# A change to a kernel

A Trainium2 kernel in raw Bass. Each change is traced through the code before it is run; then its result is given, and at the end why.

## The inputs

The reference program's inputs, by name, type and shape:

~~~text
x: float32 [3125, 256]
src: int32 [50000]
dst: int32 [50000]
edge_weight: float32 [50000]
L0_gnn_W: float32 [4, 256, 64]
L0_gnn_a_src: float32 [4, 64, 1]
L0_gnn_a_dst: float32 [4, 64, 1]
L0_mix_W_qkv: float32 [256, 384]
L0_mix_W_out: float32 [128, 256]
L0_mix_b_out: float32 [256]
L0_ffn_attention_mask: float32 [8, 1, 1, 128]
L0_ffn_wr: float32 [256, 1]
L0_ffn_br: float32 [1]
L0_ffn_w1: float32 [256, 1024]
L0_ffn_b1: float32 [1024]
L0_ffn_w2: float32 [1024, 256]
L0_ffn_b2: float32 [256]
~~~

## The kernel

This version passes the check below. Parts that the changes do not touch are left out, as marked.

~~~python
from contextlib import ExitStack
import numpy as np
import concourse.bass as bass
from concourse import mybir
P = 128
F32 = mybir.dt.float32
BF16 = mybir.dt.bfloat16
I32 = mybir.dt.int32
U16 = mybir.dt.uint16
ALU = mybir.AluOpType
ACT = mybir.ActivationFunctionType
AX = mybir.AxisListType
HEADS, OUT_F = 4, 64
MIX_HEADS, DIM_HEAD = 4, 32
NEG_SLOPE, LN_EPS, DEN_EPS = 0.2, 1e-5, 1e-10
LOWEST = -3.0e38
TILES = 4
RING = 4
LISTS = 8
BODY = 5
def gps_layer(nc, x_in, src_in, dst_in, ew_in, gw_in, gas_in, gad_in, wqkv_in, wout_in, bout_in,
              wr_in, br_in, w1_in, b1_in, w2_in, b2_in, out):
    N, D = x_in.shape
    E = src_in.shape[0]
    NB = -(-N // P)
    REST = N - (NB - 1) * P
    HF = HEADS * OUT_F
    ROW = HF + HEADS
    QK = MIX_HEADS * DIM_HEAD
    ADV = HEADS + QK
    HW = ROW + ADV
    FF = w1_in.shape[1]
    FC = FF // P
    KC = D // P
    GE = TILES * P
    NG = -(-E // GE)
    EREST = E - (NG - 1) * GE
    PAD = GE - EREST
    PREST = EREST // TILES
    LOOPS = NG // LISTS
    KSEL = max(1, int(0.5 * N))
    KK = KSEL - 1 if KSEL > 1 else 1
    assert EREST % TILES == 0 and D == HF == 256 and NB % BODY == 0 and QK == P
    htab = nc.dram_tensor("htab", (NB * P, ROW), F32, kind="Internal").ap()
    dstu_d = nc.dram_tensor("dstu_d", (NG, GE), U16, kind="Internal").ap()
    dstm_d = nc.dram_tensor("dstm_d", (NG * GE,), I32, kind="Internal").ap()
    meta_d = nc.dram_tensor("meta_d", (NG, 3), I32, kind="Internal").ap()
    low_d = nc.dram_tensor("low_d", (NG, 1), I32, kind="Internal").ap()
    w_d = nc.dram_tensor("w_d", (NB, P), F32, kind="Internal").ap()
    with ExitStack() as ctx:
        def sb(name, shape, dt=F32):
            return ctx.enter_context(nc.sbuf_tensor(name, shape, dt))
        def sem(name):
            return ctx.enter_context(nc.semaphore(name))
        ps = ctx.enter_context(nc.psum_tensor("ps", [P, 8, 512], F32))
        x = sb("x", [P, NB, D])
        acc = sb("acc", [P, NB, ROW])
# ... lines 58 to 66 left out
        b2b = sb("b2b", [P, D])
# ... lines 68 to 71 left out
        stats = sb("stats", [P, BODY, 6])
        mv = sb("mv", [P, NB, 2])
# ... lines 74 to 103 left out
        G = sb("G", [P, RING, TILES, ROW])
        free = G[:, :, :, :].rearrange("p q k c -> p (q k c)")
        aprod = free[:, 0:2 * KC * HF].rearrange("p (s c n) -> p s c n", s=2, c=KC)
        gsc = free[:, 0:BODY * D].rearrange("p (j n) -> p j n", j=BODY)
        ob = free[:, (BODY + 2) * D:(BODY + 6) * D].rearrange("p (j n) -> p j n", j=4)
# ... lines 109 to 128 left out
        rden = sb("rden", [P, 2, NB, HEADS])
# ... lines 130 to 136 left out
        cnt = sb("cnt", [P, NB, 3])
        mw = sb("mw", [P, NB])
        rank = sb("rank", [P, NB])
        wrow = kq[:, 0, :]
        junk = kq[:, 1, :]
        wtT = sb("wtT", [NB, P])
        S = {}
        for name in ("constants_ready y_weighted gelu_table masks_ready k_padding_zero wqkv_loaded "
                     "block_iota_ready kmax_of_batch sp_go gp_go dve_go act_go deviation_ready b_out_loaded "
                     "w_loaded late_weights_loaded a_loaded w_times_a w_a_ready stats_ready mean_var_ready "
                     "rstd_ready xn_ready xn_turned xnT_ready h_projected rows_staged attn_dst_v_taken "
                     "kq_projected kq_taken b_out_added dst_loaded table_steps tables_stored ranges_loaded "
                     "last_dst_loaded padding_loaded attn_dst_split kmax_steps k_exp ksum_steps ek_turned "
                     "ek_taken context_summed context_taken c2_multiplied c2_taken mix_multiplied mix_added "
                     "edge_max logit_sum logit_leaky logit_weighted max_turned running_max max_spread "
                     "max_copied exp_ready messages_ready columns_last columns_block attn_dst_last "
                     "attn_dst_block onehot_last onehot_block summed_last summed_block added_last added_block "
                     "added_first sums_split factor_last factor_block factor_first max_kept_first "
                     "max_kept_last max_kept_block final_factors denominator_steps x1_steps weight_ready "
                     "weights_turned weights_taken weights_stored weights_spread counted rank_steps xn2_added "
                     "xn2_ready xn2_turned xn2T_ready hidden_ready gelu_ready y_ready y_taken out_staged "
                     "split_steps acc_zeroed").split():
            S[name] = sem("s_" + name)
        s_x = [sem(f"ld_x{i}") for i in range(NB // BODY)]
        s_tab = [sem(f"s_tab{i}") for i in range(BODY)]
        s_list = [sem(f"s_list{i}") for i in range(LISTS)]
        s_g = [sem(f"gathered{i}") for i in range(RING)]
        s_out = [sem(f"s_out{i}") for i in range(4)]
        FIRST_BATCHES = ((0, 1), (1, BODY - 1))
        TURN_BANKS, MIX_BANKS = (3, 4, 6), (3, 4, 6, 7)
        WT_AT = 6
        DLP = 12
        block = ctx.enter_context(nc.Block())
        def groups(step, peeled=True):
            def run(eng):
                for q in range(LISTS if peeled else 0):
                    step(q, q)
                with eng.Fori(1, LOOPS - 1):
                    for q in range(LISTS):
                        step(None, q)
                for g in range((LOOPS - 1) * LISTS, NG):
                    step(g, g % LISTS)
            return run
        numbers = iter(range(1000))
        def registers(eng, *values):
            made = []
            for v in values:
                made.append(eng.alloc_register(name=f"r{next(numbers)}"))
                eng.reg_mov(made[-1], v)
            return made
        def load_ranges(eng, regs, cursor, slot):
            eng.load([r for k in range(2) for r in regs[slot + k]], meta[0:1, bass.ds(eng.snap(cursor, min_val=0, max_val=NG // 2 - 1) * 6, 6)])
            eng.reg_add(cursor, cursor, 1)
        def blocks_of(eng, regs, slot):
            return tuple(eng.snap(r, min_val=0, max_val=NB - 1) for r in regs[slot])
        @block.sync
        def _(sp):
            with nc.allow_non_contiguous_dma(reason="weights, edge columns"):
                full = (NG - 1) * GE
                def load_tokens(i):
                    lo = i * BODY
                    if i < NB // BODY - 1:
                        sp.dma_start(x[:, lo:lo + BODY, :], x_in[lo * P:(lo + BODY) * P, :].rearrange("(b p) c -> p b c", p=P)).then_inc(s_x[i], 16)
                    else:
                        sp.dma_start(x[:, lo:NB - 1, :], x_in[lo * P:(NB - 1) * P, :].rearrange("(b p) c -> p b c", p=P)).then_inc(s_x[i], 16)
                        sp.wait_ge(S["constants_ready"], 1)
                        sp.dma_start(x[0:REST, NB - 1, :], x_in[(NB - 1) * P:N, :]).then_inc(s_x[i], 16)
# ... lines 204 to 207 left out
                for which, array in enumerate((gas_in, gad_in)):
                    sp.dma_start(avec[:, which, :], array.rearrange("(a h) o b -> a (h o b)", a=1).to_broadcast([P, HF])).then_inc(S["a_loaded"], 16)
                for kc in range(KC):
                    sp.dma_start(wbig[:, kc, HW - QK:HW], wqkv_in[kc * P:(kc + 1) * P, 2 * QK:3 * QK]).then_inc(S["wqkv_loaded"], 16)
                    sp.dma_start(wqk[:, kc, :], wqkv_in[kc * P:(kc + 1) * P, 0:2 * QK]).then_inc(S["wqkv_loaded"], 16)
                load_tokens(1)
                sp.dma_start(boutb[:, :], bout_in.rearrange("(a d) -> a d", a=1).to_broadcast([P, D])).then_inc(S["b_out_loaded"], 16)
                sp.dma_start(dl[0:NG - 1, :], dst_in[0:full].rearrange("(g j) -> g j", j=GE)).then_inc(S["dst_loaded"], 16)
                sp.dma_start(dl[NG - 1:NG, 0:EREST], dst_in[full:E].rearrange("(g j) -> g j", g=1)).then_inc(S["dst_loaded"], 16)
# ... lines 217 to 227 left out
                sp.dma_start(meta[:, :], meta_d.rearrange("(a g) c -> a (g c)", a=1)).then_inc(S["ranges_loaded"], 16)
                sp.dma_start(low[:, :], low_d.rearrange("(a g) c -> a (g c)", a=1).to_broadcast([P, NG])).then_inc(S["ranges_loaded"], 16)
                sp.wait_ge(S["tables_stored"], 80)
                sp.dma_start(dlast[0:PREST, :], dst_in[full:E].rearrange("(p k) -> p k", k=TILES)).then_inc(S["last_dst_loaded"], 16)
                def store_rows(t):
                    sp.wait_ge(S["rows_staged"], t + 1)
                    sp.dma_start(htab[t * P:(t + 1) * P, :], hst[:, t % BODY, :]).then_inc(s_tab[t % BODY], 16)
                m, row = registers(sp, 4, 0)
                def step(g, q):
# ... lines 237 to 241 left out
                    last = g == NG - 1
                    sp.dma_start(dstb[:, q, :], dstu_d[bass.ds(r, 1), :].to_broadcast([P, GE])).then_inc(s_list[q], 16)
                    sp.dma_start(dmr[:, q, :], dstm_d[bass.ds(r * GE, GE)].rearrange("(p k) -> p k", k=TILES)).then_inc(s_list[q], 16)
                    for tile, array in ((srcr, src_in), (wtr, ew_in), (dcr, dst_in)):
# ... lines 246 to 251 left out
                loads = [(wout[:, :], wout_in),
                         (b2b[:, :], b2_in.rearrange("(a d) -> a d", a=1).to_broadcast([P, D])),
                         (wrb[:, :], wr_in.rearrange("d (a b) -> a (d b)", a=1).to_broadcast([P, D])),
                         (brb[:, :], br_in.rearrange("(a b) -> a b", a=1).to_broadcast([P, 1])),
                         (b1r[:, :], b1_in.rearrange("(c k) -> c k", k=P))]
                loads += [(w1[:, c, :], w1_in[c * P:(c + 1) * P, :]) for c in range(KC)]
                loads += [(w2[:, c:c + 4, :], w2_in[c * P:(c + 4) * P, :].rearrange("(c k) f -> k c f", k=P)) for c in range(0, FC, 4)]
                for t in range(NB):
                    store_rows(t)
                    if 2 <= t < 2 + len(loads):
                        sp.dma_start(loads[t - 2][0], loads[t - 2][1]).then_inc(S["late_weights_loaded"], 16)
                    if NB - LISTS - 2 <= t < NB - 2:
                        step(t - (NB - LISTS - 2), t - (NB - LISTS - 2))
                groups(step, peeled=False)(sp)
                sp.wait_ge(S["weights_taken"], 1)
                sp.dma_start(w_d[:, :], wtT[:, :]).then_inc(S["weights_stored"], 16)
                sp.wait_ge(S["weights_stored"], 16)
                sp.dma_start(wrow, w_d.rearrange("(a b) p -> a (b p)", a=1).to_broadcast([P, NB * P])).then_inc(S["weights_spread"], 16)
                for t in range(NB):
                    rows = P if t < NB - 1 else REST
                    sp.wait_ge(S["out_staged"], t + 1)
                    sp.dma_start(out[t * P:t * P + rows, :], ob[0:rows, t % 4, :]).then_inc(s_out[t % 4], 16)
                for k in range(4):
                    sp.wait_ge(s_out[k], 16 * len(range(k, NB, 4)))
        @block.gpsimd
        def _(gp):
            gp.memset(x[:, NB - 1, :], 0.0).then_inc(S["constants_ready"], 1)
            gp.memset(dlast[:, :], -1).then_inc(S["constants_ready"], 1)
            gp.memset(neg1[:, :], -1).then_inc(S["constants_ready"], 1)
            gp.iota(iota[:, :], [[1, P]], base=0, channel_multiplier=0, allow_small_or_imprecise_dtypes=True).then_inc(S["constants_ready"], 1)
            gp.iota(part[:, :], [[0, 1]], base=0, channel_multiplier=1, allow_small_or_imprecise_dtypes=True).then_inc(S["constants_ready"], 1)
            gp.iota(nodeid[:, :], [[P, NB]], base=0, channel_multiplier=1, allow_small_or_imprecise_dtypes=True).then_inc(S["constants_ready"], 1)
            gp.iota(blkbase[:, :], [[P, NB]], base=0, channel_multiplier=0, allow_small_or_imprecise_dtypes=True).then_inc(S["constants_ready"], 1)
            gp.memset(eps[:, :], LN_EPS).then_inc(S["constants_ready"], 1)
            gp.memset(ones[:, :], 1.0).then_inc(S["constants_ready"], 1)
            gp.memset(zrow[:, :], 0.0).then_inc(S["constants_ready"], 1)
            gp.memset(et[:, :, :], LOWEST).then_inc(S["constants_ready"], 1)
            gp.memset(Rlast[:, :], LOWEST).then_inc(S["constants_ready"], 1)
            gp.memset(fsc[:, :], 0.0).then_inc(S["constants_ready"], 1)
            gp.memset(ctxT[:, :], 0.0).then_inc(S["constants_ready"], 1)
            gp.memset(acc[:, :, :], 0.0).then_inc(S["acc_zeroed"], 1)
            for name, c in dict(attn_dst_last=1, logit_sum=1, logit_leaky=1, logit_weighted=1, edge_max=1, max_turned=2, running_max=2,
                                exp_ready=3, max_spread=3, max_copied=3, messages_ready=3, onehot_last=3, summed_last=4, factor_last=4,
                                max_kept_last=4, added_last=5, columns_block=1, attn_dst_block=1, onehot_block=1, summed_block=1,
                                added_block=1, factor_block=1, max_kept_block=1, added_first=1, factor_first=1, max_kept_first=1,
                                sums_split=2).items():
                gp.sem_inc(S[name], c)
            gp.wait_ge(S["b_out_loaded"], 16)
            for t in range(NB):
                if t == NB - BODY:
                    gp.wait_ge(S["tables_stored"], 80)
                    gp.tensor_tensor(iotab, iota[:, :].unsqueeze(1).to_broadcast([P, NB, P]), blkbase[:, :].unsqueeze(2).to_broadcast([P, NB, P]), ALU.add).then_inc(S["block_iota_ready"], 1)
                gp.wait_ge(S["xn_ready"], t + 1)
                gp.tensor_tensor(x[:, t, :], x[:, t, :], boutb[:, :], ALU.add).then_inc(S["b_out_added"], 1)
            for j in range(BODY):
                gp.wait_ge(s_tab[j], 16 * (NB // BODY))
            n, lists = registers(gp, 4, 0)
            def step(g, q):
                if q == 0:
                    gp.reg_add(lists, lists, 16 * 5)
                if g == NG - 1:
                    gp.wait_ge(S["padding_loaded"], 48)
                gp.wait_ge(s_list[q], lists)
                gp.sem_inc(S["gp_go"], 1)
                if g is None or g >= RING:
                    gp.wait_ge(S["messages_ready"], n)
                    gp.sem_inc(S["gp_go"], 1)
                    gp.reg_add(n, n, 1)
                for k in range(TILES):
                    gp.indirect_dma_start(G[:, q % RING, k, :], None, htab, bass.IndirectOffsetOnAxis(ap=srcr[:, q, k:k + 1], axis=0)).then_inc(s_g[q % RING], 16)
            groups(step)(gp)
            for t in range(NB):
                gp.wait_ge(S["xn2_ready"], t + 1)
                gp.tensor_tensor(x[:, t, :], x[:, t, :], acc[:, t, 0:D], ALU.add).then_inc(S["xn2_added"], 1)
            for t in range(NB):
                gp.wait_ge(S["y_taken"], t + 1)
                gp.wait_ge(S["xn2_added"], t + 1)
                gp.wait_ge(S["rank_steps"], 2 * t + 2)
                if t >= 4:
                    gp.wait_ge(s_out[t % 4], 16 * (t // 4))
                gp.tensor_scalar(ob[:, t % 4, :], acc[:, t, 0:D], mw[:, t:t + 1], None, ALU.mult).then_inc(S["y_weighted"], 1)
                gp.wait_ge(S["y_weighted"], t + 1)
                gp.tensor_tensor(ob[:, t % 4, :], ob[:, t % 4, :], x[:, t, :], ALU.add).then_inc(S["out_staged"], 1)
        @block.tensor
        def _(pe):
            pe.wait_ge(S["constants_ready"], 15)
            def project(t):
                b = t % 2
                if t == 0:
                    pe.wait_ge(S["w_loaded"], 32)
                    pe.wait_ge(S["wqkv_loaded"], 64)
                    pe.wait_ge(S["w_a_ready"], 1)
                pe.wait_ge(S["xnT_ready"], t + 1)
                if t >= 2:
                    pe.wait_ge(S["attn_dst_v_taken"], t - 1)
                for kc in range(KC):
                    m = pe.matmul(ps[:, 2 + b, 0:HW], xnT[:, t % BODY, kc, :], wbig[:, kc, :], start=(kc == 0), stop=(kc == KC - 1))
                m.then_inc(S["h_projected"], 1)
# ... lines 350 to 373 left out
            def add_dst(p, b, columns):
                for k in range(TILES):
                    for j in range(3):
                        m = pe.matmul(ps[:, p, 4 * k:4 * k + 4], ohT[:, columns, k:GE:TILES], ad3[:, bass.ds(b, 1), j, :].rearrange("p a h -> p (a h)"),
                                      start=False, stop=False, skip_group_check=True)
                return m
            def expand(q, ready):
                first, _, last = blocks_of(pe, regs, q)
                p = q % 2
                pe.matmul(ps[:, p, 0:16], zrow[:, 0:P], zrow[:, 0:16], start=True, stop=False, skip_group_check=True)
                with pe.If(first < last):
                    with pe.Fori(first, last) as b:
                        pe.reg_add(expanded, expanded, 1)
                        pe.wait_ge(S["columns_block"], expanded)
                        add_dst(p, b, 1).then_inc(S["attn_dst_block"], 1)
                pe.wait_ge(S["columns_last"], ready)
                add_dst(p, last, 0).then_inc(S["attn_dst_last"], 1)
            def turn(q, ready):
                pe.wait_ge(S["edge_max"], ready)
                pe.transpose(ps[0:1, 2, 0:P], rm[:, q % 2:q % 2 + 1], ident[:, :]).then_inc(S["max_turned"], 1)
            def spread(q, ready):
                pe.wait_ge(S["running_max"], ready)
                if ready is n:
                    pe.wait_ge(S["exp_ready"], n)
                pe.matmul(ps[:, 5, 0:1], ones[:, :], rg[:, q % 2:q % 2 + 1], start=True, stop=True).then_inc(S["max_spread"], 1)
            def add_messages(p, tiles=range(TILES)):
                for k in tiles:
                    m = pe.matmul(ps[:, 3 + p, 0:ROW], oh[:, p, k, :], msg[:, p, k, :], start=(k == 0), stop=(k == TILES - 1))
                return m
# ... lines 403 to 421 left out
            for t in range(NB + 2):
# ... lines 423 to 433 left out
                if t >= 2:
                    u = t - 2
                    pe.wait_ge(S["ek_taken"], u + 1)
                    pe.matmul(ps[:, 7, 0:P], adv[:, u, HEADS:ADV], ekt[:, u % BODY, :], start=(u == 0), stop=(u == NB - 1)).then_inc(S["context_summed"], 1)
            spread(0, 3)
            turn(1, 3)
# ... lines 440 to 449 left out
            def step(g, q):
                sums(q, lambda: spread(q + 1, n) if g is None or g + 1 < NG else None)
                if q % 2 == 1 and (g is None or g + 3 < NG):
                    load_ranges(pe, regs, cursor, (q + 3) % LISTS)
                if g is None or g + 2 < NG:
                    turn(q + 2, n)
                if g is None or g + 3 < NG:
                    expand((q + 3) % LISTS, n)
                pe.reg_add(n, n, 1)
            groups(step)(pe)
            def turn_tokens(t):
                pe.wait_ge(S["xn2_ready"], t + 1)
                if t >= 2:
                    pe.wait_ge(S["xn2T_ready"], t - 1)
                for kc in range(KC):
                    m = pe.transpose(ps[:, t % 2, kc * P:(kc + 1) * P], acc[:, t, kc * P:(kc + 1) * P], ident[:, :])
                m.then_inc(S["xn2_turned"], 1)
            def up(t):
                pe.wait_ge(S["xn2T_ready"], t + 1)
                for half in range(2):
                    if t >= 1:
                        pe.wait_ge(S["gelu_ready"], 2 * t - 1 + half)
                    for c in range(half * FC // 2, (half + 1) * FC // 2):
                        for kc in range(KC):
                            m = pe.matmul(ps[:, 2 + half, (c % 4) * P:(c % 4 + 1) * P], w1[:, kc, c * P:(c + 1) * P], xnT[:, t % BODY, kc, :],
                                          start=(kc == 0), stop=(kc == KC - 1))
                    m.then_inc(S["hidden_ready"], 1)
            def down(t):
                pe.wait_ge(S["gelu_ready"], 2 * t + 1)
                if t == 2:
                    pe.wait_ge(S["c2_taken"], 2)
                if t >= 3:
                    pe.wait_ge(S["y_taken"], t - 2)
                for c in range(FC):
                    if c == FC // 2:
                        pe.wait_ge(S["gelu_ready"], 2 * t + 2)
                    m = pe.matmul(ps[:, 4 + t % 3, 0:D], hT[:, t % 2, c, :], w2[:, c, :], start=(c == 0), stop=(c == FC - 1))
                m.then_inc(S["y_ready"], 1)
            pe.transpose(ps[:, 6, 0:FC], b1r[:, :], ident[0:FC, 0:FC]).then_inc(S["c2_multiplied"], 1)
            turn_tokens(0)
# ... lines 490 to 500 left out
        def _(act):
            act.wait_ge(S["constants_ready"], 15)
            def deviation(base, n, mvs):
                act.wait_ge(S["mean_var_ready"], mvs)
                act.activation(sd[:, base:base + n], mv[:, base:base + n, 1:2].rearrange("p a b -> p (a b)"), ACT.Sqrt, bias=eps[:, 0:1]).then_inc(S["deviation_ready"], 1)
            def evacuate_kq(t):
                act.wait_ge(S["kq_projected"], t + 1)
                act.activation(kq[:, :, t * P:(t + 1) * P], ps[:, 4 + t % 2, 0:2 * P].rearrange("p (c n) -> p c n", c=2), ACT.Copy).then_inc(S["kq_taken"], 1)
# ... lines 509 to 521 left out
            def exponentiate(i):
                lo, hi = i * BODY * P, min((i + 1) * BODY * P, N)
                act.activation(kq[:, 0, lo:hi], kq[:, 0, lo:hi], ACT.Exp, bias=kmax[:, 1:2], accum_out=ksums[:, i:i + 1]).then_inc(S["k_exp"], 1)
            act.wait_ge(S["kmax_steps"], 2)
            exponentiate(0)
# ... lines 527 to 537 left out
            def rescale(f, p, b, done, count, fdone):
                act.sem_inc(S["act_go"], 1)
                act.activation(f[:, p:p + 1], Rlast[:, bass.ds(b, 1)], ACT.Exp, bias=negR[:, p:p + 1]).then_inc(S[done], 1)
                act.wait_ge(S[done], count)
                act.sem_inc(S["act_go"], 1)
                act.activation(Rlast[:, bass.ds(b, 1)], Rsb[:, p:p + 1], ACT.Copy).then_inc(S[fdone], 1)
            def split_sums(q):
                first, start, _ = blocks_of(act, regs, q)
                with act.If(first < start):
                    act.wait_ge(S["summed_last"], n)
                    act.sem_inc(S["act_go"], 1)
                    before = act.snap(n, min_val=5, max_val=NG + 4) - 5
                    for half in range(2):
                        act.activation(parts[:, half, :], ps[:, 3 + q % 2, 0:ROW], ACT.Copy, scale=mask[:, half, bass.ds(before, 1)]).then_inc(S["sums_split"], 1)
            def step(g, q):
# ... lines 553 to 560 left out
                act.wait_ge(S["max_copied"], copies)
                act.activation(msg[:, p, :, HF:ROW], et[:, p, 0:16].rearrange("p (k h) -> p k h", k=TILES), ACT.Exp, bias=negR[:, p:p + 1]).then_inc(S["exp_ready"], 1)
                act.wait_ge(S["added_last"], n)
                act.wait_ge(S["max_kept_last"], n)
# ... lines 565 to 583 left out
            act.wait_ge(S["masks_ready"], 2)
            groups(step)(act)
            act.wait_ge(S["added_last"], n)
            split_sums((NG - 1) % LISTS)
            act.wait_ge(S["max_kept_last"], n)
            act.wait_ge(S["max_kept_block"], blocks)
            act.wait_ge(S["max_kept_first"], joined)
            act.activation(Fin[:, :], Rlast[:, :], ACT.Exp, bias=negR[:, (NG - 1) % 2:(NG - 1) % 2 + 1]).then_inc(S["final_factors"], 1)
            act.wait_ge(S["c2_multiplied"], 2)
            act.activation(b1[:, :], ps[:, 6, 0:FC], ACT.Copy).then_inc(S["c2_taken"], 1)
            def take_tokens(t):
                act.wait_ge(S["xn2_turned"], t + 1)
                if t >= BODY:
                    act.wait_ge(S["hidden_ready"], 2 * (t - BODY + 1))
                act.activation(xnT[:, t % BODY, :, :], ps[:, t % 2, 0:D].rearrange("p (c n) -> p c n", c=KC), ACT.Copy).then_inc(S["xn2T_ready"], 1)
            for base, n in FIRST_BATCHES:
                deviation(base, n, NB + base + n)
                if base == 0:
                    take_tokens(0)
            act.activation(negR[:, 0:1], eps[:, 0:1], ACT.Gelu_apprx_tanh).then_inc(S["gelu_table"], 1)
            for t in range(NB):
                if t + 1 < NB:
                    take_tokens(t + 1)
                if t >= 2:
                    act.wait_ge(S["y_ready"], t - 1)
                for half in range(2):
                    act.wait_ge(S["hidden_ready"], 2 * t + 1 + half)
                    for c in range(half * FC // 2, (half + 1) * FC // 2):
                        m = act.activation(hT[:, t % 2, c, :], ps[:, 2 + half, (c % 4) * P:(c % 4 + 1) * P], ACT.Gelu_apprx_tanh, bias=b1[:, c:c + 1])
                    m.then_inc(S["gelu_ready"], 1)
                if t == BODY - 2:
                    deviation(BODY, NB - BODY, 2 * NB)
                if t == WT_AT:
                    act.wait_ge(S["weights_turned"], 1)
                    act.activation(wtT[:, :], ps[0:NB, 7, 0:P], ACT.Copy).then_inc(S["weights_taken"], 1)
        @block.vector
        def _(dve):
            dve.wait_ge(S["constants_ready"], 14)
            dve.tensor_scalar(ident[:, :], iota[:, :], part[:, 0:1], None, ALU.is_equal).then_inc(S["constants_ready"], 1)
            dve.tensor_scalar(tri[:, :], iota[:, :], part[:, 0:1], None, ALU.is_lt)
            def statistics(base, n, st0):
                for j in range(n):
                    dve.bn_stats(stats[:, j, :], x[:, base + j, :]).then_inc(S["stats_ready"], 1)
                dve.wait_ge(S["stats_ready"], st0 + n)
                for j in range(n):
                    dve.bn_aggr(mv[:, base + j, :], stats[:, j, :]).then_inc(S["mean_var_ready"], 1)
            def invert(base, n, k):
                dve.wait_ge(S["deviation_ready"], k)
                dve.reciprocal(rstd[:, base:base + n], sd[:, base:base + n]).then_inc(S["rstd_ready"], 1)
                dve.wait_ge(S["rstd_ready"], k)
            def normed(t):
                return dve.tensor_scalar(xn[:, t % BODY, :], x[:, t, :], mv[:, t, 0:1], rstd[:, t:t + 1], ALU.subtract, ALU.mult)
            def evacuate_h(t):
                dve.wait_ge(S["h_projected"], t + 1)
                if t >= BODY:
                    dve.wait_ge(s_tab[t % BODY], 16 * (t // BODY))
                dve.tensor_copy(hst[:, t % BODY, :], ps[:, 2 + t % 2, 0:ROW]).then_inc(S["rows_staged"], 1)
                dve.tensor_copy(adv[:, t, :], ps[:, 2 + t % 2, ROW:HW]).then_inc(S["attn_dst_v_taken"], 1)
# ... lines 642 to 645 left out
            for s in range(2):
                dve.tensor_tensor(aprod[:, s, :, :], wbig[:, :, 0:HF], avec[:, s:s + 1, :].to_broadcast([P, KC, HF]), ALU.mult).then_inc(S["w_times_a"], 1)
            dve.wait_ge(S["w_times_a"], 2)
            for s in range(2):
# ... lines 650 to 654 left out
            def one_block_statistics(t):
                if t % BODY == 0:
                    dve.wait_ge(s_x[t // BODY], 16 if t < NB - BODY else 32)
                    dve.wait_ge(S["mean_var_ready"], t)
                dve.bn_stats(stats[:, t % BODY, :], x[:, t, :]).then_inc(S["stats_ready"], 1)
                if t % BODY == BODY - 1:
                    dve.wait_ge(S["stats_ready"], t + 1)
                    for j in range(BODY):
                        dve.bn_aggr(mv[:, t + 1 - BODY + j, :], stats[:, j, :]).then_inc(S["mean_var_ready"], 1)
            for t in range(BODY, 2 * BODY):
                one_block_statistics(t)
            invert(BODY, BODY, 2)
            for t in range(NB):
# ... lines 668 to 673 left out
                if t == 0:
# ... lines 675 to 694 left out
                    dve.wait_ge(S["table_steps"], 10)
                    dve.tensor_tensor(dn[:, 5:6], dn[:, 4:5], dn[:, 3:4], ALU.mult).then_inc(S["table_steps"], 1)
                    dve.wait_ge(S["table_steps"], 11)
                    dve.tensor_tensor(mm[:, 1:2], mm[:, 2:3], dn[:, 5:6], ALU.subtract).then_inc(S["table_steps"], 1)
# ... lines 699 to 707 left out
            dve.wait_ge(S["kmax_steps"], 1)
            dve.tensor_scalar(kmax[:, 1:2], kmax[:, 0:1], -1.0, None, ALU.mult).then_inc(S["kmax_steps"], 1)
            dve.memset(kq[:, 0, N:NB * P], 0.0).then_inc(S["k_padding_zero"], 1)
            dve.wait_ge(S["attn_dst_v_taken"], NB)
            dve.tensor_copy(ad3[:, :, 0, :], adv[:, :, 0:HEADS]).then_inc(S["split_steps"], 1)
            dve.wait_ge(S["split_steps"], 1)
            dve.tensor_tensor(adr[:, :, 0, :], adv[:, :, 0:HEADS], ad3[:, :, 0, :], ALU.subtract).then_inc(S["split_steps"], 1)
            dve.wait_ge(S["split_steps"], 2)
            dve.tensor_copy(ad3[:, :, 1, :], adr[:, :, 0, :]).then_inc(S["split_steps"], 1)
# ... lines 717 to 727 left out
                def of_last():
                    dve.tensor_scalar(ohT[:, 0, :], dstb[:, q, :], nodeid[:, bass.ds(last, 1)], None, ALU.is_equal).then_inc(S["columns_last"], 1)
# ... lines 730 to 746 left out
            def look_up(q):
                if q % 2 == 0:
                    load_ranges(dve, regs, cursor, q)
                if q == 0:
                    dve.reg_add(lists, lists, 16 * 5)
            def logits(q, ready, g=None):
                p = q % 2
                e = et[:, p, 0:16]
                e16 = e.rearrange("p (k h) -> p k h", k=TILES)
                def add():
                    if q % RING == 0:
                        dve.reg_add(rows, rows, 16 * TILES)
                    dve.wait_ge(s_g[q % RING], rows)
                    if g == NG - 1:
                        dve.wait_ge(S["padding_loaded"], 48)
                    dve.wait_ge(S["attn_dst_last"], ready)
                    dve.tensor_tensor(e16, ps[:, p, 0:16].rearrange("p (k h) -> p k h", k=TILES), G[:, q % RING, :, HF:ROW], ALU.add).then_inc(S["logit_sum"], 1)
                def leak():
                    dve.wait_ge(S["logit_sum"], ready)
                    dve.scalar_tensor_tensor(out=e, in0=e, scalar=NEG_SLOPE, in1=e, op0=ALU.mult, op1=ALU.max).then_inc(S["logit_leaky"], 1)
                def weight():
                    dve.wait_ge(S["logit_leaky"], ready)
                    dve.tensor_tensor(e16, e16, wtr[:, q, :].unsqueeze(2).to_broadcast([P, TILES, HEADS]), ALU.mult).then_inc(S["logit_weighted"], 1)
                def reduce():
                    dve.wait_ge(S["logit_weighted"], ready)
                    dve.tensor_reduce(rm[:, p:p + 1], e, AX.X, ALU.max).then_inc(S["edge_max"], 1)
                return add, leak, weight, reduce
            def group_max(q, ready):
                dve.wait_ge(S["max_turned"], ready)
                before = LOWEST if ready == 3 else rg[:, (q + 1) % 2:(q + 1) % 2 + 1]
                dve.tensor_scalar(rj[:, :], ps[0:1, 2, 0:P], before, LOWEST, ALU.max, ALU.max, accum_out=rg[:, q % 2:q % 2 + 1]).then_inc(S["running_max"], 1)
            def messages(q):
                p = q % 2
                dve.wait_ge(S["exp_ready"], n)
                ex = msg[:, p, :, HF:ROW].unsqueeze(3).to_broadcast([P, TILES, HEADS, OUT_F])
                dve.tensor_tensor(msg[:, p, :, 0:HF].rearrange("p k (h o) -> p k h o", h=HEADS),
                                  G[:, q % RING, :, 0:HF].rearrange("p k (h o) -> p k h o", h=HEADS), ex, ALU.mult).then_inc(S["messages_ready"], 1)
            def add_block(b, factor, sums, done):
                a = acc[:, bass.ds(b, 1), :].rearrange("p a c -> p (a c)")
                dve.scalar_tensor_tensor(out=a, in0=a, scalar=factor, in1=sums, op0=ALU.mult, op1=ALU.add).then_inc(S[done], 1)
            def one_hot(g, q, b, done):
                d = dlast[:, :] if g == NG - 1 else dcr[:, q, :]
                dve.tensor_tensor(oh[:, q % 2, :, :], iotab[:, bass.ds(b, 1), :].to_broadcast([P, TILES, P]), d.unsqueeze(2).to_broadcast([P, TILES, P]), ALU.is_equal).then_inc(S[done], 1)
            def add_last(q, between=lambda: None):
                first, start, last = blocks_of(dve, regs, q)
# ... lines 792 to 812 left out
            def visit(g, q, between):
# ... lines 814 to 833 left out
                with dve.Else():
                    dve.tensor_tensor(oh[:, q % 2, :, :], iota[:, :].unsqueeze(1).to_broadcast([P, TILES, P]),
                                      dmr[:, q, :].unsqueeze(2).to_broadcast([P, TILES, P]), ALU.is_equal).then_inc(S["onehot_last"], 1)
                    if g is None or g + 1 < NG:
                        group_max(q + 1, n)
# ... lines 839 to 852 left out
            dve.wait_ge(S["k_exp"], NB // BODY)
            dve.tensor_reduce(ksum[:, 0:1], ksums[:, :], AX.X, ALU.add).then_inc(S["ksum_steps"], 1)
            dve.wait_ge(S["ksum_steps"], 1)
            dve.reciprocal(ksum[:, 1:2], ksum[:, 0:1]).then_inc(S["ksum_steps"], 1)
# ... lines 857 to 861 left out
            dve.wait_ge(S["ksum_steps"], 2)
            dve.tensor_scalar(C2[:, :], ps[:, 6, 0:D], ksum[:, 1:2], float(DIM_HEAD) ** -0.5, ALU.mult, ALU.mult).then_inc(S["c2_taken"], 1)
            dve.wait_ge(S["b_out_added"], NB)
            for t in range(NB):
                dve.wait_ge(S["mix_multiplied"], t + 1)
                dve.tensor_tensor(x[:, t, :], ps[:, MIX_BANKS[t % 4], 0:D], x[:, t, :], ALU.add).then_inc(S["mix_added"], 1)
            def step(g, q):
                add, leak, weight, reduce = [lambda: None] * 4
# ... lines 870 to 884 left out
            groups(step)(dve)
            add_last((NG - 1) % LISTS)
            dve.reg_add(n, n, 1)
            dve.wait_ge(S["added_last"], n)
            dve.wait_ge(S["added_block"], visited)
            dve.wait_ge(S["final_factors"], 1)
            fb = Fin[:, :].unsqueeze(2).to_broadcast([P, NB, HEADS])
            dve.tensor_tensor(rden[:, 0, :, :], acc[:, 0:NB, HF:ROW], fb, ALU.mult).then_inc(S["denominator_steps"], 1)
            dve.wait_ge(S["denominator_steps"], 1)
            dve.tensor_scalar(rden[:, 1, :, :], rden[:, 0, :, :], DEN_EPS, None, ALU.add).then_inc(S["denominator_steps"], 1)
            dve.wait_ge(S["denominator_steps"], 2)
            dve.reciprocal(rden[:, 0, :, :], rden[:, 1, :, :]).then_inc(S["denominator_steps"], 1)
            dve.wait_ge(S["denominator_steps"], 3)
            dve.tensor_tensor(rden[:, 1, :, :], rden[:, 0, :, :], fb, ALU.mult).then_inc(S["denominator_steps"], 1)
            dve.wait_ge(S["denominator_steps"], 4)
            def add_graph(base, n):
                for j in range(n):
                    t = base + j
                    r = rden[:, 1, t, :].unsqueeze(2).to_broadcast([P, HEADS, OUT_F])
                    dve.tensor_tensor(gsc[:, j, :].rearrange("p (h o) -> p h o", h=HEADS), acc[:, t, 0:HF].rearrange("p (h o) -> p h o", h=HEADS), r, ALU.mult).then_inc(S["x1_steps"], 1)
                dve.wait_ge(S["x1_steps"], 2 * base + n)
                for j in range(n):
                    t = base + j
                    dve.tensor_tensor(x[:, t, :], x[:, t, :], gsc[:, j, :], ALU.add).then_inc(S["x1_steps"], 1)
                dve.wait_ge(S["x1_steps"], 2 * (base + n))
                statistics(base, n, NB + base)
            def norm_tokens(t):
                dve.tensor_scalar(acc[:, t, 0:D], x[:, t, :], mv[:, t, 0:1], rstd[:, t:t + 1], ALU.subtract, ALU.mult).then_inc(S["xn2_ready"], 1)
            def weigh_tokens(t):
                dve.wait_ge(S["xn2_ready"], t + 1)
                if t:
                    dve.wait_ge(S["weight_ready"], t)
                dve.tensor_tensor_reduce(wprod[:, :], acc[:, t, 0:D], wrb[:, :], 1.0, brb[:, 0:1], ALU.mult, ALU.add, wtok[:, t:t + 1]).then_inc(S["weight_ready"], 1)
            def take_output(t):
                dve.wait_ge(S["y_ready"], t + 1)
                dve.wait_ge(S["xn2_added"], t + 1)
                dve.wait_ge(S["weight_ready"], t + 1)
                dve.tensor_tensor(acc[:, t, 0:D], ps[:, 4 + t % 3, 0:D], b2b[:, :], ALU.add).then_inc(S["y_taken"], 1)
            for k, (base, n) in enumerate(FIRST_BATCHES):
                add_graph(base, n)
                invert(base, n, NB // BODY + 1 + k)
                for t in range(base, base + n):
                    norm_tokens(t)
            for i in range(1, NB // BODY):
                add_graph(i * BODY, BODY)
            invert(BODY, NB - BODY, NB // BODY + 1 + len(FIRST_BATCHES))
            for t in range(BODY, NB):
                norm_tokens(t)
                weigh_tokens(t - BODY)
                if t % 4 == 3:
                    take_output(t // 4 - 1)
            for t in range(NB - BODY, NB):
                weigh_tokens(t)
            taken = NB // 4 - 1
            def rank_tokens(t):
                wt = wtok[:, t:t + 1]
                lo, hi = t * P, min((t + 1) * P, N)
                if t:
                    dve.wait_ge(S["counted"], 3 * t)
                    dve.tensor_scalar(junk[:, 0:lo], wrow[:, 0:lo], wt, 0.0, ALU.is_ge, ALU.add, accum_out=cnt[:, t, 0:1]).then_inc(S["counted"], 1)
                else:
                    dve.memset(cnt[:, t, 0:1], 0.0).then_inc(S["counted"], 1)
                dve.tensor_scalar(junk[:, lo:N], wrow[:, lo:N], wt, 0.0, ALU.is_gt, ALU.add, accum_out=cnt[:, t, 1:2]).then_inc(S["counted"], 1)
                dve.scalar_tensor_tensor(out=wprod[:, 0:hi - lo], in0=wrow[:, lo:hi], scalar=wt, in1=tri[:, 0:hi - lo], op0=ALU.is_equal, op1=ALU.mult, accum_out=cnt[:, t, 2:3]).then_inc(S["counted"], 1)
                dve.wait_ge(S["counted"], 3 * t + 3)
                dve.tensor_reduce(rank[:, t:t + 1], cnt[:, t, :], AX.X, ALU.add).then_inc(S["rank_steps"], 1)
                dve.wait_ge(S["rank_steps"], 2 * t + 1)
                dve.scalar_tensor_tensor(out=mw[:, t:t + 1], in0=rank[:, t:t + 1], scalar=float(KK), in1=wt, op0=ALU.is_lt, op1=ALU.mult).then_inc(S["rank_steps"], 1)
            ranked = 0
            for t in range(taken, NB):
                take_output(t)
                if t == WT_AT + 1:
                    dve.wait_ge(S["weights_spread"], 16)
                if t >= WT_AT + 1:
                    for _ in range(min(1 + t % 2, NB - ranked)):
                        rank_tokens(ranked)
                        ranked += 1
            assert ranked == NB
_INS = ["x", "src", "dst", "edge_weight", "L0_gnn_W", "L0_gnn_a_src", "L0_gnn_a_dst", "L0_mix_W_qkv", "L0_mix_W_out",
        "L0_mix_b_out", "L0_ffn_wr", "L0_ffn_br", "L0_ffn_w1", "L0_ffn_b1", "L0_ffn_w2", "L0_ffn_b2"]
def kernel(**inputs):
    import concourse.bacc as _bacc
    from concourse.bass_utils import run_bass_kernel_spmd as _run
    nc = _bacc.Bacc("TRN2", target_bir_lowering=False, num_devices=1)
    arrays, args = {}, []
    for name in _INS:
        a = np.ascontiguousarray(inputs[name])
        arrays[f"in_{name}"] = a
        args.append(nc.dram_tensor(f"in_{name}", a.shape, mybir.dt.from_np(a.dtype), kind="ExternalInput").ap())
    out = nc.dram_tensor("out_0", inputs["x"].shape, F32, kind="ExternalOutput").ap()
    gps_layer(nc, *args, out)
    r = _run(nc, [arrays], core_ids=[0])
    return r.results[0]["out_0"]
~~~

## The check

Each version is built for the chip and then run in the instruction-level simulator with its race detector on. The run must end, and the outputs must be finite and agree with the reference within bounds. A version can fail by a data race, a semaphore race, a deadlock, NaN or inf, wrong values, a read of memory that it has not written, or a refusal by the build. The simulator fills memory that was never written with NaN and refuses most reads of bytes that still belong to an earlier tile. The race detector takes semaphore waits and drains, with what follows from them, as order. Queue order serves between TensorE's matmuls and transposes, except in the row-tile case below; on another engine it does not order a compute instruction's write after an earlier compute instruction's read, whatever the distance. It also counts as data races, when nothing orders them, two engines on one PSUM bank and 32-partition quadrant, reads included; two matmuls from different row tiles of one tiling mode into one bank and quadrant; and two Pool instructions in which different Q7 cores both read or both write the same 16 partitions, the cores being counted from each operand's start partition. A wait on an engine's compute instruction covers its earlier compute instructions. Most reads of SBUF or PSUM bytes last written under another tensor's name are refused, padding included.

## Change 1, to the kernel above

~~~diff
--- before.py
+++ after.py
@@ -154,7 +154,7 @@
                      "added_first sums_split factor_last factor_block factor_first max_kept_first "
                      "max_kept_last max_kept_block final_factors denominator_steps x1_steps weight_ready "
                      "weights_turned weights_taken weights_stored weights_spread counted rank_steps xn2_added "
-                     "xn2_ready xn2_turned xn2T_ready hidden_ready gelu_ready y_ready y_taken out_staged "
+                     "xn2_ready output_based direct_out xn2_turned xn2T_ready hidden_ready gelu_ready y_ready y_taken out_staged "
                      "split_steps acc_zeroed").split():
             S[name] = sem("s_" + name)
         s_x = [sem(f"ld_x{i}") for i in range(NB // BODY)]
@@ -162,9 +162,10 @@
         s_list = [sem(f"s_list{i}") for i in range(LISTS)]
         s_g = [sem(f"gathered{i}") for i in range(RING)]
         s_out = [sem(f"s_out{i}") for i in range(4)]
-        FIRST_BATCHES = ((0, 1), (1, BODY - 1))
+        BATCHES = ((0, 2), (2, 8), (8, NB))
         TURN_BANKS, MIX_BANKS = (3, 4, 6), (3, 4, 6, 7)
-        WT_AT = 6
+        WT_AT = 8
+        DIRECT = NB - 2
         DLP = 12
         block = ctx.enter_context(nc.Block())
         def groups(step, peeled=True):
@@ -269,7 +270,10 @@
                 sp.dma_start(wrow, w_d.rearrange("(a b) p -> a (b p)", a=1).to_broadcast([P, NB * P])).then_inc(S["weights_spread"], 16)
                 for t in range(NB):
                     rows = P if t < NB - 1 else REST
-                    sp.wait_ge(S["out_staged"], t + 1)
+                    if t < DIRECT:
+                        sp.wait_ge(S["out_staged"], t + 1)
+                    else:
+                        sp.wait_ge(S["direct_out"], t - DIRECT + 1)
                     sp.dma_start(out[t * P:t * P + rows, :], ob[0:rows, t % 4, :]).then_inc(s_out[t % 4], 16)
                 for k in range(4):
                     sp.wait_ge(s_out[k], 16 * len(range(k, NB, 4)))
@@ -324,14 +328,20 @@
                 gp.wait_ge(S["xn2_ready"], t + 1)
                 gp.tensor_tensor(x[:, t, :], x[:, t, :], acc[:, t, 0:D], ALU.add).then_inc(S["xn2_added"], 1)
             for t in range(NB):
-                gp.wait_ge(S["y_taken"], t + 1)
                 gp.wait_ge(S["xn2_added"], t + 1)
                 gp.wait_ge(S["rank_steps"], 2 * t + 2)
                 if t >= 4:
                     gp.wait_ge(s_out[t % 4], 16 * (t // 4))
-                gp.tensor_scalar(ob[:, t % 4, :], acc[:, t, 0:D], mw[:, t:t + 1], None, ALU.mult).then_inc(S["y_weighted"], 1)
+                if t < DIRECT:
+                    gp.wait_ge(S["y_taken"], t + 1)
+                    gp.tensor_scalar(ob[:, t % 4, :], acc[:, t, 0:D], mw[:, t:t + 1], None, ALU.mult).then_inc(S["y_weighted"], 1)
+                else:
+                    gp.tensor_scalar(ob[:, t % 4, :], b2b[:, :], mw[:, t:t + 1], None, ALU.mult).then_inc(S["y_weighted"], 1)
                 gp.wait_ge(S["y_weighted"], t + 1)
-                gp.tensor_tensor(ob[:, t % 4, :], ob[:, t % 4, :], x[:, t, :], ALU.add).then_inc(S["out_staged"], 1)
+                if t < DIRECT:
+                    gp.tensor_tensor(ob[:, t % 4, :], ob[:, t % 4, :], x[:, t, :], ALU.add).then_inc(S["out_staged"], 1)
+                else:
+                    gp.tensor_tensor(x[:, t, :], ob[:, t % 4, :], x[:, t, :], ALU.add).then_inc(S["output_based"], 1)
         @block.tensor
         def _(pe):
             pe.wait_ge(S["constants_ready"], 15)
@@ -596,10 +606,8 @@
                 if t >= BODY:
                     act.wait_ge(S["hidden_ready"], 2 * (t - BODY + 1))
                 act.activation(xnT[:, t % BODY, :, :], ps[:, t % 2, 0:D].rearrange("p (c n) -> p c n", c=KC), ACT.Copy).then_inc(S["xn2T_ready"], 1)
-            for base, n in FIRST_BATCHES:
-                deviation(base, n, NB + base + n)
-                if base == 0:
-                    take_tokens(0)
+            deviation(0, BATCHES[0][1], NB + BATCHES[0][1])
+            take_tokens(0)
             act.activation(negR[:, 0:1], eps[:, 0:1], ACT.Gelu_apprx_tanh).then_inc(S["gelu_table"], 1)
             for t in range(NB):
                 if t + 1 < NB:
@@ -611,8 +619,9 @@
                     for c in range(half * FC // 2, (half + 1) * FC // 2):
                         m = act.activation(hT[:, t % 2, c, :], ps[:, 2 + half, (c % 4) * P:(c % 4 + 1) * P], ACT.Gelu_apprx_tanh, bias=b1[:, c:c + 1])
                     m.then_inc(S["gelu_ready"], 1)
-                if t == BODY - 2:
-                    deviation(BODY, NB - BODY, 2 * NB)
+                for at, (lo, hi) in zip((0, 3), BATCHES[1:]):
+                    if t == at:
+                        deviation(lo, hi - lo, NB + hi)
                 if t == WT_AT:
                     act.wait_ge(S["weights_turned"], 1)
                     act.activation(wtT[:, :], ps[0:NB, 7, 0:P], ACT.Copy).then_inc(S["weights_taken"], 1)
@@ -897,17 +906,16 @@
             dve.wait_ge(S["denominator_steps"], 3)
             dve.tensor_tensor(rden[:, 1, :, :], rden[:, 0, :, :], fb, ALU.mult).then_inc(S["denominator_steps"], 1)
             dve.wait_ge(S["denominator_steps"], 4)
-            def add_graph(base, n):
-                for j in range(n):
-                    t = base + j
-                    r = rden[:, 1, t, :].unsqueeze(2).to_broadcast([P, HEADS, OUT_F])
-                    dve.tensor_tensor(gsc[:, j, :].rearrange("p (h o) -> p h o", h=HEADS), acc[:, t, 0:HF].rearrange("p (h o) -> p h o", h=HEADS), r, ALU.mult).then_inc(S["x1_steps"], 1)
-                dve.wait_ge(S["x1_steps"], 2 * base + n)
-                for j in range(n):
-                    t = base + j
-                    dve.tensor_tensor(x[:, t, :], x[:, t, :], gsc[:, j, :], ALU.add).then_inc(S["x1_steps"], 1)
-                dve.wait_ge(S["x1_steps"], 2 * (base + n))
-                statistics(base, n, NB + base)
+            def add_graph(t):
+                r = rden[:, 1, t, :].unsqueeze(2).to_broadcast([P, HEADS, OUT_F])
+                g = gsc[:, t % BODY, :]
+                dve.tensor_tensor(g.rearrange("p (h o) -> p h o", h=HEADS), acc[:, t, 0:HF].rearrange("p (h o) -> p h o", h=HEADS), r, ALU.mult).then_inc(S["x1_steps"], 1)
+                dve.wait_ge(S["x1_steps"], 2 * t + 1)
+                dve.tensor_tensor(x[:, t, :], x[:, t, :], g, ALU.add).then_inc(S["x1_steps"], 1)
+                dve.wait_ge(S["x1_steps"], 2 * t + 2)
+                dve.bn_stats(stats[:, t % BODY, :], x[:, t, :]).then_inc(S["stats_ready"], 1)
+                dve.wait_ge(S["stats_ready"], NB + t + 1)
+                dve.bn_aggr(mv[:, t, :], stats[:, t % BODY, :]).then_inc(S["mean_var_ready"], 1)
             def norm_tokens(t):
                 dve.tensor_scalar(acc[:, t, 0:D], x[:, t, :], mv[:, t, 0:1], rstd[:, t:t + 1], ALU.subtract, ALU.mult).then_inc(S["xn2_ready"], 1)
             def weigh_tokens(t):
@@ -920,22 +928,33 @@
                 dve.wait_ge(S["xn2_added"], t + 1)
                 dve.wait_ge(S["weight_ready"], t + 1)
                 dve.tensor_tensor(acc[:, t, 0:D], ps[:, 4 + t % 3, 0:D], b2b[:, :], ALU.add).then_inc(S["y_taken"], 1)
-            for k, (base, n) in enumerate(FIRST_BATCHES):
-                add_graph(base, n)
-                invert(base, n, NB // BODY + 1 + k)
-                for t in range(base, base + n):
+            def write_output(t):
+                dve.wait_ge(S["y_ready"], t + 1)
+                dve.wait_ge(S["output_based"], t - DIRECT + 1)
+                dve.wait_ge(S["rank_steps"], 2 * t + 2)
+                dve.scalar_tensor_tensor(out=ob[:, t % 4, :], in0=ps[:, 4 + t % 3, 0:D], scalar=mw[:, t:t + 1], in1=x[:, t, :], op0=ALU.mult, op1=ALU.add).then_inc(S["direct_out"], 1)
+            for k, (lo, hi) in enumerate(BATCHES[:2]):
+                for t in range(lo, hi):
+                    add_graph(t)
+                invert(lo, hi - lo, NB // BODY + 1 + k)
+                for t in range(lo, hi):
                     norm_tokens(t)
-            for i in range(1, NB // BODY):
-                add_graph(i * BODY, BODY)
-            invert(BODY, NB - BODY, NB // BODY + 1 + len(FIRST_BATCHES))
-            for t in range(BODY, NB):
+            taken = 0
+            lo, hi = BATCHES[2]
+            for t in range(lo, hi):
+                add_graph(t)
+                if t in (lo + 6, lo + 11, lo + 15):
+                    take_output(taken)
+                    taken += 1
+            invert(lo, hi - lo, NB // BODY + 3)
+            for t in range(lo, hi):
                 norm_tokens(t)
-                weigh_tokens(t - BODY)
-                if t % 4 == 3:
-                    take_output(t // 4 - 1)
-            for t in range(NB - BODY, NB):
+                weigh_tokens(t - lo)
+                if t in (lo, lo + 7, lo + 14):
+                    take_output(taken)
+                    taken += 1
+            for t in range(hi - lo, NB):
                 weigh_tokens(t)
-            taken = NB // 4 - 1
             def rank_tokens(t):
                 wt = wtok[:, t:t + 1]
                 lo, hi = t * P, min((t + 1) * P, N)
@@ -952,13 +971,19 @@
                 dve.scalar_tensor_tensor(out=mw[:, t:t + 1], in0=rank[:, t:t + 1], scalar=float(KK), in1=wt, op0=ALU.is_lt, op1=ALU.mult).then_inc(S["rank_steps"], 1)
             ranked = 0
             for t in range(taken, NB):
-                take_output(t)
-                if t == WT_AT + 1:
+                if t == WT_AT:
                     dve.wait_ge(S["weights_spread"], 16)
-                if t >= WT_AT + 1:
+                if t >= WT_AT:
                     for _ in range(min(1 + t % 2, NB - ranked)):
                         rank_tokens(ranked)
                         ranked += 1
+                if t < DIRECT:
+                    take_output(t)
+                else:
+                    while ranked < NB:
+                        rank_tokens(ranked)
+                        ranked += 1
+                    write_output(t)
             assert ranked == NB
 _INS = ["x", "src", "dst", "edge_weight", "L0_gnn_W", "L0_gnn_a_src", "L0_gnn_a_dst", "L0_mix_W_qkv", "L0_mix_W_out",
         "L0_mix_b_out", "L0_ffn_wr", "L0_ffn_br", "L0_ffn_w1", "L0_ffn_b1", "L0_ffn_w2", "L0_ffn_b2"]
~~~

### Trace

1. The diff, in order.
 - Semaphores `output_based` and `direct_out` are added.
 - `FIRST_BATCHES` becomes `BATCHES = ((0, 2), (2, 8), (8, NB))`, `WT_AT` goes from 6 to 8, and `DIRECT = NB - 2`.
 - SP: the last two stores wait on `direct_out` instead of `out_staged`.
 - Pool: for the last two tokens blocks, `ob` gets `b2b * mw`, and `x[:, t, :]` gets that plus `x`, signalled by `output_based`.
 - ACT: one deviation before the loop, two more at t = 0 and t = 3.
 - DVE: `add_graph` works per block with `gsc` and `stats` slot `t % BODY`; `write_output` is new and reads PSUM bank `4 + t % 3`.
 - DVE: the schedule of `add_graph`, `norm_tokens`, `weigh_tokens`, `take_output` and `rank_tokens` is rewritten.

2. Names. `output_based` and `direct_out` stand in the list that fills `S`, so both exist. SP waits `direct_out` for 1 at t = NB-2 and 2 at NB-1; `write_output` increments once each. `out_staged` reaches NB-2, and SP waits at most for that. These counts close.

3. `BATCHES` and the deviation counts. `invert` takes k = NB//BODY+1, +2 and +3. ACT issues deviations (0,2), (2,6 wide) and (8,NB-8 wide), three increments, with waits on `mean_var_ready` of NB+2, NB+8 and 2·NB. `add_graph(t)` brings that semaphore to NB+t+1, so after t = 1 it is NB+2 and after t = 7 it is NB+8. The counts match.

4. ACT at the start. Does the second deviation inside the loop starve the first trip? `take_tokens(0)` and `take_tokens(1)` need `xn2_turned` 2, hence `xn2_ready` 2, which the first batch of two gives. The PE order between `turn_tokens` and `up` is in left-out lines 490 to 500, so no claim is made on how far ahead PE turns.

5. `add_graph`, slot reuse. Is the write of `gsc[:, t % BODY, :]` at t = 5 ordered after the read at t = 0? The read is the add that brings `x1_steps` to 2, and `dve.wait_ge(S["x1_steps"], 2 * t + 2)` at t = 0 covers it. For `stats`, `bn_aggr` of t = 0 precedes t = 1's multiply, and the wait for `x1_steps` 3 covers earlier DVE instructions, that `bn_aggr` included. `bn_stats` at t = 5 therefore follows it. `bn_aggr` waits for `NB + t + 1`, its own `bn_stats`. `norm_tokens` overwrites `acc[:, t, 0:D]` after the waits on the multiply that read it. All close.

6. The third batch, traced with lo = 8. The loop is
 `add_graph(t)` / `if t in (lo + 6, lo + 11, lo + 15): take_output(taken)`.
 It runs t = 8, 9, ..., 14. At t = 14, `taken` is 0, so `take_output(0)` is issued. Its waits are unchanged context:
 `dve.wait_ge(S["y_ready"], t + 1)` for 1,
 `dve.wait_ge(S["xn2_added"], t + 1)` for 1,
 `dve.wait_ge(S["weight_ready"], t + 1)` for 1.

7. Can each of these be met at that point? `xn2_added` 1 comes from Pool after `xn2_ready` 1, which batch 0 delivered. `y_ready` 1 depends on PE `down(0)`, which needs `gelu_ready` 2; nothing printed ties that to the third batch. The third wait remains: who has incremented `weight_ready` by then?

8. The printed increments of `weight_ready`: only `tensor_tensor_reduce(wprod[:, :], ...)` in `weigh_tokens`, on DVE. Its calls are `weigh_tokens(t - lo)` in the norm loop after `invert(lo, hi - lo, NB // BODY + 3)`, and the tail `for t in range(hi - lo, NB)`. Neither of the first two batches calls it: their body is `add_graph`, `invert` and `norm_tokens`. So `weigh_tokens(0)` is issued on DVE only after the whole add loop and the third `invert`.

9. Is there an initial credit? Pool's `gp.sem_inc` dictionary lists `attn_dst_last`, `logit_sum` and others, with no `weight_ready`. The function itself relies on exact counts: `weigh_tokens(t)` waits for `weight_ready` t before reusing `wprod`, so a hidden credit would break that wait. Before the change, `weigh_tokens(0)` ran at t = 5 and `take_output(0)` at t = 7, after it. No printed line supplies a value of 1 early.

10. Could DVE pass over the wait? It stands in DVE's own instruction stream, and `weigh_tokens(0)` lies behind it in that same stream. The Trainium skill's PSUM page states that the VectorE queue is strict FIFO, so the later instruction cannot overtake. DVE waits for an increment that only DVE can make later.

11. Does the size of NB matter? NB is a multiple of 5. With NB = 20 the add loop covers 8 to 19 and still contains 14; with NB = 25 it covers 8 to 24. Either way the first `take_output` comes at t = 14, ahead of any `weigh_tokens`. The stall holds on every schedule.

12. What the others do. ACT reaches `deviation(8, NB - 8, 2 * NB)` at t = 3 and needs `mean_var_ready` 2·NB; DVE has stopped at NB+15. Even without this wait ACT would have no way to raise `weight_ready`. Pool waits for `xn2_ready` 9, and SP for `out_staged` 1. Nothing frees DVE.

13. Remaining places, briefly. Operands of `write_output`: one PSUM tensor, one SBUF tensor and an SBUF `[P, 1]` scalar, legal on VectorE. Pool's new operands `b2b`, `mw`, `x` and `ob` are all SBUF, and no PSUM is touched. `ob` starts at `(BODY+2)*D`, past `gsc`, which ends at `BODY*D`. Bank reuse by `down(NB-1)` needs `y_taken` NB-3, and `y_taken` would end at NB-2. For ranking, `while ranked < NB` makes the assertion hold for NB = 20 or 25. The layout of `ob` and the bank reuse would only matter past the stall.

14. Weighing. The one certain fault is step 8 to 10: `take_output(0)` at t = 14 waits for `weight_ready` 1, whose sole producer comes later on the same in-order queue. No race was found in the work before it, the unseen PE lines excepted. The forecast is that the run stops with DVE, ACT, Pool and SP waiting: a deadlock.

Verdict before the run: it deadlocks (chance of passing: 3 in 100).

### Result

The version deadlocked.

~~~text
DeadlockException: Deadlock detected!
simulate(): machine quiescent with 62 timeline(s) still parked — deadlock:
  core 0 I-1049: parked on SemWait { wait: SyncWait { sync_type: semaphore, id: 188, ant_name: Some("s_xn2_ready"), wait_mode: sem_ge_imm, wait_value: Some(9), wait_reg: None }, receive_overhead_ns: 35 }
  core 0 I-14847: parked on SemWait { wait: SyncWait { sync_type: semaphore, id: 180, ant_name: Some("s_weight_ready"), wait_mode: sem_ge_imm, wait_value: Some(1), wait_reg: None }, receive_overhead_ns: 7 }
[cut]
~~~

## Trying a fix

Step 8 found it: I-14847's wait for `s_weight_ready` 1 is `take_output(0)` at t = 14; I-1049's wait for `s_xn2_ready` 9 follows from it. The message is cut. Weighings 0 to 2 must precede the add loop, and the later indices must shift with them.

~~~diff
--- before.py
+++ after.py
@@ -942,4 +942,6 @@
             taken = 0
             lo, hi = BATCHES[2]
+            for t in range(lo - BODY):
+                weigh_tokens(t)
             for t in range(lo, hi):
                 add_graph(t)
@@ -950,9 +952,9 @@
             for t in range(lo, hi):
                 norm_tokens(t)
-                weigh_tokens(t - lo)
+                weigh_tokens(t - BODY)
                 if t in (lo, lo + 7, lo + 14):
                     take_output(taken)
                     taken += 1
-            for t in range(hi - lo, NB):
+            for t in range(NB - BODY, NB):
                 weigh_tokens(t)
             def rank_tokens(t):
~~~

With lo = 8, tokens 0 to 2 are weighed before the add loop, 3 to NB-6 beside the norms and the last five in the tail: each once, in order. Every `take_output` then follows its weighing, and its wait still guards `acc`. The early weighings read weights whose loading is likely ordered through PE's `hidden_ready`. The layout of `wprod`, PE's left-out loop and the untried `write_output` path remain the risks; a pass is likely. Chance of passing: 84 in 100.

The patched version passed the check.

The pass confirms the diagnosis; the patched version was not run on a chip. The hunks passed together, so none is proven alone. The patch cures the fault: it moves the producer forward, restores the lag of `BODY` and leaves the waits of `take_output` in place. It gives up starting `add_graph(8)` before weighings 0 to 2. The forecast was too strict in saying that weighings 0 to 2 must precede the add loop: for the wait on `weight_ready` it is enough that each weighing comes before the `take_output` of the same index on DVE, so by the counts they could also stand, in order, inside that loop. The forecast's ordering through `hidden_ready` was a guess at left-out PE lines.

## Why change 1 failed

The rule comes from the code: a wait must not stand, in one engine's stream, ahead of an increment that it needs to reach its count. In the passing kernel the same wait was met, since `weigh_tokens(t - BODY)` had run for 0 to 2 before `take_output(0)`. A chip would hang too: the Trainium skill's PSUM page calls the VectorE queue strict FIFO, so no later instruction could raise the semaphore. Not run on a chip.

The trace in hindsight. Steps 8 to 10 decided it. Step 12 is false in "SP for `out_staged` 1": before that loop SP meets `sp.wait_ge(S["weights_taken"], 1)`, which ACT raises only at t = `WT_AT` = 8, and ACT cannot get past `deviation(8, NB - 8, 2 * NB)` at t = 3 because DVE stops at NB + 15 of `mean_var_ready`. SP therefore parks on `weights_taken`. The verdict does not rest on this. Step 4 left the PE order in unseen lines open, and step 7 did likewise for `y_ready`; the pass shows that neither stalls the patched version in the simulator. The places closed in step 13 also stand in the patched version.

To carry over. When calls are moved earlier in one engine's stream, take each semaphore the moved call waits on, list its producers and their new positions, and check that no increment that the wait needs to reach its count sits later in that same stream.
